# A change to a kernel

A Trainium2 kernel in raw Bass. Each change is traced through the code before it is run; then its result is given, and at the end why.

## The inputs

The reference program's inputs, by name, type and shape:

~~~text
r_dense_input: float32 [2048, 13]
r_sparse_input: int32 [2048, 26]
L0_rec_dense_embed: float32 [13, 64]
L0_rec_sparse_embed: float32 [26, 1250, 64]
L0_rec_lin_w: float32 [1, 2496]
L0_rec_lin_b: float32 [1]
L0_rec_dnn_w0: float32 [1024, 2496]
L0_rec_dnn_b0: float32 [1024]
L0_rec_dnn_w1: float32 [512, 1024]
L0_rec_dnn_b1: float32 [512]
L0_rec_dnn_w2: float32 [256, 512]
L0_rec_dnn_b2: float32 [256]
L0_rec_dnn_out_w: float32 [1, 256]
L0_rec_dnn_out_b: float32 [1]
L0_rec_att_dnn_w0: float32 [1024, 2496]
L0_rec_att_dnn_b0: float32 [1024]
L0_rec_att_dnn_w1: float32 [512, 1024]
L0_rec_att_dnn_b1: float32 [512]
L0_rec_att_dnn_w2: float32 [256, 512]
L0_rec_att_dnn_b2: float32 [256]
L0_rec_att_dnn_out_w: float32 [1, 256]
L0_rec_att_dnn_out_b: float32 [1]
L0_rec_att_wq: float32 [3, 64, 64]
L0_rec_att_wv: float32 [3, 64, 64]
L0_rec_att_wr: float32 [3, 64, 64]
~~~

## The kernel

This version passes the check below. Parts that the changes do not touch are left out, as marked.

~~~python
from contextlib import ExitStack
import numpy as np
import concourse.bass as bass
from concourse import mybir
F32 = mybir.dt.float32
F32R = mybir.dt.float32r
I32 = mybir.dt.int32
ALU = mybir.AluOpType
ACT = mybir.ActivationFunctionType
AX_X = mybir.AxisListType.X
P = 128
E = 64
H = 8
D = 8
HALVES = 2
QUADS = 4
LAYERS = 3
PACK = 3
LANES = 4
GROUPS = 8
# ... lines 21 to 26 stand in the diff
    p = np.arange(P)
    lane = (p // D) % LANES
    c = {}
    c["ident"] = np.eye(P)
    c["same_sample"] = (lane[:, None] == lane[None, :]) & (lane[:, None] < PACK)
    c["is_sample"] = lane[:, None] == np.arange(PACK)[None, :]
    c["minus_diag"] = -1.0 * ((p % F)[:, None] == np.arange(F)[None, :])
    ones = (p // F)[:, None] == (p // F)[None, :]
    c["ones_block"] = ones
    sample = p // F
    v = np.zeros((P, D))
    for s in range(PACK):
        v[:, s] = sample == s
    v[:, PACK] = sample == 0
    c["sum_columns"] = v
    return {k: np.ascontiguousarray(a, dtype=np.float32) for k, a in c.items()}
def build_kernel(nc, a, out):
    B = a["dense"].shape[0]
    ND, NS = a["dense"].shape[1], a["sparse"].shape[1]
    F = ND + NS
    K0 = F * E
# ... lines 48 to 54 stand in the diff
        lin_sum = sb("lin_sum", [P, TILES])
        dnn_sum = sb("dnn_sum", [P, TILES])
        att_sum = sb("att_sum", [P, TILES])
        ident = sb("ident", [P, P])
        def clear(sems):
            with nc.Block() as block:
                @block.sync
                def _(sp):
                    for s in sems[0::4]:
                        sp.sem_clear(s)
                @block.scalar
                def _(act):
                    for s in sems[1::4]:
                        act.sem_clear(s)
                @block.vector
                def _(dve):
                    for s in sems[2::4]:
                        dve.sem_clear(s)
                @block.tensor
                def _(pe):
                    for s in sems[3::4]:
# ... lines 76 to 82 stand in the diff
    B, ND = a["dense"].shape
    NS = a["sparse"].shape[1]
    ROWS = a["table"].shape[0] // NS
    K0, H1 = a[pre + "_w0"].shape
    H2, H3 = a[pre + "_w1"].shape[1], a[pre + "_w2"].shape[1]
    TILES = B // P
    KC = -(-K0 // P)
    KL = K0 - (KC - 1) * P
    Q = BATCH // P
    BATCHES = B // BATCH
    TILES1, TILES2, TILES3 = H1 // P, H2 // P, H3 // P
    with ExitStack() as ctx:
        sb = lambda name, shape, dt=F32: ctx.enter_context(nc.sbuf_tensor(f"{pre}_{name}", shape, dt))
        psum = lambda name, shape: ctx.enter_context(nc.psum_tensor(f"{pre}_{name}", shape, F32))
        w0 = sb("w0_sb", [P, KC, H1])
        w1 = sb("w1_sb", [P, TILES1, H2])
        w2 = sb("w2_sb", [P, TILES2, H3])
        w3 = sb("w3_sb", [P, TILES3])
        biases = [sb(f"b{n}_sb", [P, w // P]) for n, w in enumerate((H1, H2, H3))]
        x = sb("x", [P, Q, K0])
        xT = sb("xT", [P, KC, BATCH])
# ... lines 104 to 148 left out
        def load_weights(eng):
            full = K0 // P
            for t in range(TILES1):
# ... lines 152 to 154 left out
                eng.dma_start(w0[0:KL, full, cols], a[pre + "_w0"][full * P:K0, cols]).then_inc(w0_in[t], 16)
# ... lines 156 to 173 left out
        def dense_rows(dve, n):
            nc.vector.tensor_copy(rows_now[:], rows[:, bass.ds(n * Q, Q), :]).then_inc(rows_ready, 1)
            dve.wait_ge(embed_in, 16)
            for q in range(Q):
                dense_q = dense[:, bass.ds(n * Q + q, 1), :].rearrange("p t n -> p (t n)")
                nc.vector.tensor_tensor(x[:, q, 0:ND * E].rearrange("p (f e) -> p f e", e=E),
                                        embed.rearrange("p (f e) -> p f e", e=E),
                                        dense_q.unsqueeze(2).to_broadcast([P, ND, E]), ALU.mult) \
                  .then_inc(dense_done, 1)
        def linear(dve):
# ... lines 184 to 186 left out
            nc.vector.tensor_scalar(lin_acc, xT[:, 0, :], lin_w[:, 0:1], None, ALU.mult).then_inc(lin_step, 1)
            for c in range(1, KC):
                k = P if c < KC - 1 else KL
                dve.wait_ge(lin_step, c)
                nc.vector.scalar_tensor_tensor(out=lin_acc[0:k], in0=xT[0:k, c, :], scalar=lin_w[0:k, c:c + 1],
                                               in1=lin_acc[0:k], op0=ALU.mult, op1=ALU.add).then_inc(lin_step, 1)
        def linear_sum(pe):
            pe.wait_ge(lin_step, KC)
            for q in range(Q):
                last = nc.tensor.matmul(psY[:, 1, q:q + 1], lin_acc[:, q * P:(q + 1) * P], ones[:],
                                        start=True, stop=True)
            last.then_inc(lin_done, 1)
# ... lines 199 to 209 left out
        def turn_rows(pe, n):
            for c in range(KC):
# ... lines 212 to 214 left out
                for q in range(Q):
# ... lines 216 to 220 left out
                    last = nc.tensor.transpose(psT[0:k, c % 3, q * P:(q + 1) * P], x[:, q, c * P:c * P + k], ident[:])
                last.then_inc(turned, 1)
        def copy_rows(eng, j):
            for c in range(j, KC, 2):
                k = P if c < KC - 1 else KL
                eng.wait_ge(turned, c + 1)
                dst, src = xT[0:k, c, :], psT[0:k, c % 3, :]
                ins = nc.scalar.activation(dst, src, ACT.Copy) if j else nc.vector.tensor_copy(dst, src)
                ins.then_inc(copied[j], 1)
        def body(n, last_turn):
            with nc.Block() as block:
# ... lines 232 to 243 left out
                def _(pe):
                    tile = 0
                    for layer, (src, w, kc, tiles) in enumerate(((xT, w0, KC, TILES1), (h[0], w1, TILES1, TILES2),
# ... lines 247 to 253 left out
                        for t in range(tiles):
# ... lines 255 to 258 left out
                            for c in range(kc):
                                k = KL if layer == 0 and c == KC - 1 else P
                                last = nc.tensor.matmul(ps[:, tile % 4, :], w[0:k, c, t * P:(t + 1) * P],
                                                        src[0:k, c, :], start=(c == 0), stop=(c == kc - 1))
                            last.then_inc(product, 1)
# ... lines 264 to 269 left out
                    for q in range(Q):
                        for c in range(TILES3):
                            last = nc.tensor.matmul(psY[:, 0, q:q + 1], h[2][:, c, q * P:(q + 1) * P], w3[:, c:c + 1],
                                                    start=(c == 0), stop=(c == TILES3 - 1))
                    last.then_inc(y_done, 1)
                @block.scalar
                def _(act):
                    act.wait_ge(biases_in, BIASES)
                    tile = 0
                    for layer, tiles in enumerate((TILES1, TILES2, TILES3)):
# ... lines 280 to 301 left out
            clear(sems)
        if gathers:
            with nc.Block() as block:
                @block.sync
                def _(sp):
# ... lines 307 to 310 left out
                    sp.dma_start(ident[:], a["ident"]).then_inc(small_in, 16)
# ... lines 312 to 321 left out
                def _(dve):
# ... lines 323 to 327 left out
                    nc.vector.tensor_scalar(wrap, idx_f, 0.0, float(ROWS), ALU.is_lt, ALU.mult).then_inc(idx_step, 1)
# ... lines 329 to 373 left out
        clear(sems)
# ... lines 375 to 378 left out
def attention_stage(nc, sem, a, x_dram, att_dram, ident, clear, F, K0, STEPS):
    T = PACK * F
    HF = GROUPS * F
    HC = QUADS * F
    SCALE = float(D) ** -0.5
    PAIR = 2
    PT = PAIR * F
    TT = GROUPS // PAIR
    SPLIT = 3
    HS = HF // SPLIT
    PIECES = HALVES * SPLIT
    UNITS = LAYERS * STREAMS
    WT = LAYERS * HALVES * HALVES
    HI, LO = 0, 1
    PRODUCTS = ((HI, HI), (HI, LO), (LO, HI))
    with ExitStack() as ctx:
        sb = lambda name, shape, dt=F32: ctx.enter_context(nc.sbuf_tensor(name, shape, dt))
        psum = lambda name, shape: ctx.enter_context(nc.psum_tensor(name, shape, F32))
        wq, wv, wr = (sb(n, [P, 2, LAYERS, HALVES, HALVES, P], F32R) for n in ("wq", "wv", "wr"))
        is_sample = sb("is_sample", [P, PACK])
        minus_diag = sb("minus_diag", [P, F])
        ones_block = sb("ones_block", [P, P], F32R)
        v_sb = sb("v_sb", [T, GROUPS, H, 32])
        o_sb = sb("o_sb", [P, HALVES, HF])
        xt = [sb(f"xt{s}", [PT, TT, PACK, E]) for s in range(STREAMS)]
        xL = [sb(f"xL{s}", [P, 2, HALVES, HF], F32R) for s in range(STREAMS)]
        q_bd = [sb(f"q_bd{s}", [P, HALVES, GROUPS, T]) for s in range(STREAMS)]
        q_heads = [sb(f"q_heads{s}", [P, HALVES, GROUPS, QUADS, F]) for s in range(STREAMS)]
        x_perm = sb("x_perm", [PT, TT, HALVES, P])
        recips_wide = sb("recips_wide", [HS, PIECES, P])
        psP = psum("psP", [P, HALVES, 512])
        psO = psum("psO", [P, HALVES, 512])
# ... lines 411 to 415 left out
        with ExitStack() as early:
# ... lines 417 to 420 left out
            with nc.Block() as block:
                @block.sync
                def _(sp):
                    for dst, name in ((same_sample, "same_sample"), (ones_raw, "ones_block"),
                                      (sum_columns, "sum_columns"), (is_sample, "is_sample"),
                                      (minus_diag, "minus_diag")):
                        sp.dma_start(dst[:], a[name]).then_inc(consts_in, 16)
# ... lines 428 to 430 left out
                def _(pool):
                    nc.gpsimd.memset(x_perm[:], 0.0).then_inc(consts_ready, 1)
                    nc.gpsimd.memset(xL[STREAMS - 1][:].bitcast(F32), 0.0).then_inc(consts_ready, 1)
                    for s in range(STREAMS):
                        nc.gpsimd.memset(q_heads[s][:], 0.0).then_inc(consts_ready, 1)
                @block.vector
                def _(dve):
                    nc.vector.memset(o_sb[:], 1.0).then_inc(consts_ready, 1)
                    nc.vector.memset(psO[:], 1.0).then_inc(consts_ready, 1)
                    dve.wait_ge(consts_in, 128)
                    for k, (n, w) in enumerate((("wq", wq), ("wv", wv), ("wr", wr))):
                        w_hi, w_lo = (w[:, part].rearrange("p l i o n -> p (l i o) n") for part in (HI, LO))
                        nc.vector.tensor_tensor(raw[n][:], raw[n][:], same_sample[:].unsqueeze(1).to_broadcast(
                            [P, WT, P]), ALU.mult).then_inc(consts_step, 1)
                        dve.wait_ge(consts_step, 2 * k + 1)
                        nc.vector.tensor_copy(w_hi, raw[n][:]).then_inc(consts_step, 1)
                        dve.wait_ge(consts_step, 2 * k + 2)
                        nc.vector.tensor_tensor(w_lo, raw[n][:], w_hi.bitcast(F32), ALU.subtract) \
                          .then_inc(consts_ready, 1)
                    nc.vector.tensor_copy(ones_block[:], ones_raw[:]).then_inc(consts_ready, 1)
                    nc.vector.tensor_copy(
                        v_sb[:, :, :, PACK * D:32].rearrange("p g h c -> p (g h) c"),
                        sum_columns[0:T, :].unsqueeze(1).to_broadcast([T, GROUPS * H, D])).then_inc(consts_ready, 1)
        m = sb("m", [T, 4, H])
        m_hi = sb("m_hi", [T, 4, H], F32R)
        m_lo = sb("m_lo", [T, 4, H])
        m_diag = sb("m_diag", [T, 3, 2, H, F], F32R)
        e_sb = sb("e_sb", [T, 3, H, F])
        recips = sb("recips", [HS, PIECES, QUADS * LANES])
        mixed = sb("mixed", [P, HALVES, HF])
        q_sb = sb("q_sb", [P, HALVES, HF])
        v_bd = [sb(f"v_bd{s}", [P, HALVES, GROUPS, T]) for s in range(STREAMS)]
        x_out = sb("x_out", [P, GROUPS, HALVES, F])
        xt_in = [sem(f"xt_in{s}") for s in range(STREAMS)]
        permuted = sem("permuted")
        widened = sem("widened")
        turned = sem("rows_turned")
        taken_hi = sem("taken_hi")
        taken_lo = sem("taken_lo")
        hi_ready = sem("hi_ready")
        lo_ready = sem("lo_ready")
        q_done = sem("q_done")
        q_copied = sem("q_copied")
        q_spread = sem("q_spread")
        vals_done = sem("vals_done")
        vals_spread = sem("vals_spread")
        v_done = sem("v_done")
        v_copied = sem("v_copied")
        s_done = sem("s_done")
        max_done = sem("max_done")
        hi_done = sem("max_hi_done")
        rest_done = sem("max_rest_done")
        diag_ready = sem("diag_ready")
        shifted = sem("shifted")
        exp_done = sem("exp_done")
        mix_done = sem("mix_done")
        o_copied = sem("o_copied")
        sums_turned = sem("sums_turned")
        recip_done = sem("recip_done")
        recip_back = sem("recip_back")
        normed = sem("normed")
        res_done = sem("res_done")
        res_added = sem("res_added")
        stored = sem("stored")
        x_out_set = sem("x_out_set")
        sems = xt_in + [taken_hi, taken_lo, permuted, widened, turned, hi_ready, lo_ready, q_done, q_copied, q_spread, vals_done,
                        vals_spread, v_done, v_copied, s_done, max_done, hi_done, rest_done, diag_ready, shifted,
                        exp_done, mix_done, o_copied, sums_turned, recip_done, recip_back, normed, res_done,
                        res_added]
        def load_xt(eng, s, row):
            for t in range(TT):
                for g in range(PAIR):
                    src = x_dram[bass.ds(row + PACK * (t * PAIR + g), PACK), :].rearrange("s (f e) -> f s e", e=E)
                    eng.dma_start(xt[s][g * F:(g + 1) * F, t, :, :], src).then_inc(xt_in[s], 16)
        XT = 16 * TT * PAIR
        def store_out(sp, row):
            for q in range(QUADS):
                for k in range(PACK):
                    dst = att_dram[bass.ds(row, CHUNK), :].rearrange("(g s) n -> s g n", s=PACK)[k].rearrange(
                        "g (q d c) -> q d g c", q=QUADS, d=D)[q]
                    sp.dma_start(dst, x_out[32 * q + D * k:32 * q + D * (k + 1), :, :, :].rearrange(
                        "p g h f -> p g (h f)")).then_inc(stored, 16)
        STORE = 16 * QUADS * PACK
        def pe_turn(pe):
            for hf in range(HALVES):
                for t in range(TT):
                    last = nc.tensor.transpose(psP[:, hf, t * PT:(t + 1) * PT], x_perm[:, t, hf, :],
                                               ident[0:PT, 0:PT])
            last.then_inc(turned, 1)
        def pe_project(pe, s, w, layer, done, halves=range(HALVES)):
            for ho in halves:
                steps = [(hi, wp, xp) for wp, xp in PRODUCTS for hi in range(HALVES)]
                for n, (hi, wp, xp) in enumerate(steps):
                    last = nc.tensor.matmul(psP[:, ho, 0:HF], w[:, wp, layer, hi, ho, :], xL[s][:, xp, hi, :],
                                            start=(n == 0), stop=(n == len(steps) - 1))
            if ho == HALVES - 1:
                last.then_inc(done, 1)
        def pe_values(pe, s, pair):
            for j in range(PAIR):
                for hf in range(HALVES):
                    last = nc.tensor.transpose(psV[0:T, (j * HALVES + hf) * P:(j * HALVES + hf + 1) * P],
                                               v_bd[s][:, hf, pair * PAIR + j, :], ident[:])
            last.then_inc(v_done, 1)
        def pe_turn_sums(pe):
            for hf in range(HALVES):
                for c in range(SPLIT):
                    last = nc.tensor.transpose(psP[0:HS, hf, c * P:(c + 1) * P],
                                               o_sb[:, hf, c * HS:(c + 1) * HS], ident[:])
            last.then_inc(sums_turned, 1)
        def pe_turn_back(pe):
            for hf in range(HALVES):
                for c in range(SPLIT):
                    last = nc.tensor.transpose(psP[:, hf, c * HS:(c + 1) * HS], recips_wide[:, hf * SPLIT + c, :],
                                               ident[0:HS, 0:HS])
            last.then_inc(recip_back, 1)
        def dve_recip(dve):
            for hf in range(HALVES):
                src = psP[0:HS, hf, 0:SPLIT * P].rearrange("p (c r) -> p c r", r=32)[:, :, PACK * D:PACK * D + LANES]
                last = nc.vector.reciprocal(recips[:, hf * SPLIT:(hf + 1) * SPLIT, :].rearrange(
                    "p c (q r) -> p (c q) r", q=QUADS), src)
            last.then_inc(recip_done, 1)
        def act_widen(act):
            nc.scalar.activation(recips_wide.rearrange("p c (r d) -> p c r d", d=D),
                                 recips[:].unsqueeze(3).to_broadcast([HS, PIECES, QUADS * LANES, D]), ACT.Copy) \
              .then_inc(widened, 1)
        def dve_norm(dve):
            nc.vector.tensor_tensor(mixed[:], o_sb[:], psP[:, :, 0:HF], ALU.mult).then_inc(normed, 1)
        def dve_add(dve):
            nc.vector.tensor_tensor(mixed[:], mixed[:], psP[:, :, 0:HF], ALU.add).then_inc(res_added, 1)
        def dve_copy_mixed(dve):
            nc.vector.tensor_copy(o_sb[:], psO[:, :, 0:HF]).then_inc(o_copied, 1)
        def act_relu(act, s, is_out):
            if is_out:
                nc.scalar.activation(x_out[:].rearrange("p g h f -> p h g f"),
                                     mixed[:].rearrange("p h (g f) -> p h g f", f=F), ACT.Relu) \
                  .then_inc(hi_ready, 1)
            else:
                nc.scalar.activation(xL[s][:, HI], mixed[:], ACT.Relu).then_inc(hi_ready, 1)
        def dve_low(dve, s):
            nc.vector.scalar_tensor_tensor(out=xL[s][:, LO], in0=mixed[:], scalar=0.0,
                                           in1=xL[s][:, HI].bitcast(F32), op0=ALU.max, op1=ALU.subtract) \
              .then_inc(lo_ready, 1)
        def act_take(act, s):
            nc.scalar.activation(xL[s][:, HI], psP[:, :, 0:HF], ACT.Copy).then_inc(taken_hi, 1)
        def dve_take_low(dve, s):
            nc.vector.tensor_tensor(xL[s][:, LO], psP[:, :, 0:HF], xL[s][:, HI].bitcast(F32), ALU.subtract) \
              .then_inc(taken_lo, 1)
        def permute(pool, s, t):
            nc.gpsimd.tensor_copy(
                x_perm[:, t, :, :].rearrange("p h (q s d) -> p (h q) s d", s=LANES, d=D)[:, :, 0:PACK, :],
                xt[s][:, t, :, :].rearrange("p s (h d) -> p h s d", d=D)).then_inc(permuted, 1)
        def act_copy_q(act):
            nc.scalar.activation(q_sb[:], psP[:, :, 0:HF], ACT.Copy).then_inc(q_copied, 1)
        def by_group(t):
            return t[:].rearrange("p h (g f) -> p (h g) f", f=F)
        def q_block(eng, s, k):
            return nc.vector.tensor_scalar(q_bd[s][:].rearrange("p h g t -> p (h g) t")[:, :, k * F:(k + 1) * F],
                                           by_group(q_sb), is_sample[:, k:k + 1], None, ALU.mult)
        def q_head(engine, s, k):
            rows = slice(32 * k, 32 * k + 32)
            dst = q_heads[s][rows, :, :, k, :].rearrange("p h g f -> p (h g) f")
            src = q_sb[rows].rearrange("p h (g f) -> p (h g) f", f=F)
# ... lines 593 to 602 stand in the diff
                psV[0:T, :].rearrange("p (j c) -> p j c", c=32)[:, :, 0:PACK * D],
                ACT.Copy).then_inc(v_copied, 1)
        clear([consts_in])
        with nc.Block() as block:
            @block.sync
            def _(sp):
# ... lines 609 to 616 stand in the diff
                for t in range(TT):
                    permute(pool, 0, t)
                pool.wait_ge(xt_in[1], XT)
                pool.wait_ge(turned, 1)
                for t in range(TT):
                    permute(pool, 1, t)
            @block.tensor
            def _(pe):
                pe.wait_ge(permuted, TT)
                pe_turn(pe)
                pe.wait_ge(taken_lo, 1)
                pe_project(pe, 0, wq, 0, q_done)
                pe.wait_ge(q_copied, 1)
                pe_project(pe, 0, wv, 0, vals_done)
            @block.scalar
            def _(act):
                act.wait_ge(turned, 1)
                act_take(act, 0)
                act.wait_ge(q_done, 1)
                act_copy_q(act)
                act.wait_ge(q_copied, 1)
                q_head(nc.scalar, 0, 0)
# ... lines 639 to 646 stand in the diff
                dve.wait_ge(taken_hi, 1)
                dve_take_low(dve, 0)
                dve.wait_ge(q_copied, 1)
                for k in range(PACK):
                    q_block(dve, 0, k)
                q_head(nc.vector, 0, 2)
                q_head(nc.vector, 0, 3).then_inc(q_spread, 1)
        clear(sems)
        TURN_X, VALUES, TURN_SUMS, QUERY, TURN_BACK, RESIDUAL = 0, 1, 3, 4, 5, 6
        PAIR_AT = (0, 2, 3, 5)
        PERMUTE = 3
        SLOTS = GROUPS * UNITS
        SHIFT, MIX = 2, 3
        stream = lambda u: u % UNITS % STREAMS
        layer = lambda u: u % UNITS // STREAMS
        is_out = [layer(u - 1) == LAYERS - 1 for u in range(UNITS)]
        turns_x = [layer(u + 1) == 0 for u in range(UNITS)]
        assert all(is_out[u - 1] == turns_x[u] for u in range(UNITS))
        outs = lambda u: sum(is_out[:u + 1])
        turned_at = lambda u: sum(turns_x[:u + 1])
        with nc.Fori(0, STEPS) as turn:
# ... lines 668 to 681 stand in the diff
                    for n in range(SLOTS + MIX):
                        u, g = n // GROUPS, n % GROUPS
                        s = stream(u)
                        if n < SLOTS:
                            if g == 0 and u:
                                pe.wait_ge(q_spread, 2 * u)
                            if n >= 3:
                                pe.wait_ge(exp_done, n - 2)
                            for hf in range(HALVES):
                                last = nc.tensor.matmul(psS[0:T, n % 3, hf * HC:(hf + 1) * HC],
                                                        q_bd[s][:, hf, g, :], q_heads[s][:, hf, g, :, :],
                                                        start=(hf == 0), stop=False, skip_group_check=True)
                            last.then_inc(s_done, 1)
                        if SHIFT <= n < SLOTS + SHIFT:
                            k = n - SHIFT
                            pe.wait_ge(diag_ready, 2 * (k + 1))
                            for part in (HI, LO):
                                last = nc.tensor.matmul(psS[0:T, k % 3, 0:H * F], ones_block[0:T, 0:T],
                                                        m_diag[:, k % 3, part].rearrange("p h f -> p (h f)"),
                                                        start=False, stop=(part == LO), skip_group_check=True)
                            last.then_inc(shifted, 1)
                        if n >= MIX:
                            mu, mg = (n - MIX) // GROUPS, (n - MIX) % GROUPS
                            if mg == 0 and mu:
                                pe.wait_ge(o_copied, mu)
                            if mg % PAIR == 0:
                                pe.wait_ge(v_copied, TT * mu + mg // PAIR + 1)
                            pe.wait_ge(exp_done, n - MIX + 1)
                            for h in range(H):
                                hf, q = h // QUADS, h % QUADS
                                last = nc.tensor.matmul(
                                    psO[32 * q:32 * q + PACK * (D + 1), hf, mg * F:(mg + 1) * F],
                                    v_sb[:, mg, h, 0:PACK * (D + 1)], e_sb[:, (n - MIX) % 3, h, :],
                                    start=True, stop=True)
                            last.then_inc(mix_done, 1)
                        if n < SLOTS:
                            if g == TURN_X and turns_x[u]:
                                if u:
                                    pe.wait_ge(permuted, TT * turned_at(u - 1))
                                    pe.wait_ge(res_added, u)
                                pe_turn(pe)
                            if g == VALUES:
                                if turns_x[u]:
                                    pe.wait_ge(taken_lo, turned_at(u))
# ... lines 726 to 742 stand in the diff
                                pe_project(pe, stream(u + 1), wq, layer(u + 1), q_done)
                            if g == TURN_BACK:
                                pe.wait_ge(q_copied, u + 1)
                                pe.wait_ge(widened, u + 1)
                                pe_turn_back(pe)
                            if g == RESIDUAL:
# ... lines 749 to 754 stand in the diff
                        u, g = n // GROUPS, n % GROUPS
                        dve.wait_ge(s_done, n + 1)
                        if n >= 4:
                            dve.wait_ge(diag_ready, 2 * (n - 3))
                        nc.vector.tensor_reduce(
                            m[:, n % 4, :], psS[0:T, n % 3, 0:H * F].rearrange("p (h f) -> p h f", h=H),
                            AX_X, ALU.max).then_inc(max_done, 1)
# ... lines 762 to 780 stand in the diff
                        nc.vector.tensor_tensor(m_lo[:, n % 4, :], m[:, n % 4, :], m_hi[:, n % 4, :].bitcast(F32),
                                                ALU.subtract).then_inc(rest_done, 1)
# ... lines 783 to 788 stand in the diff
                                dve.wait_ge(widened, u)
                            dve_recip(dve)
                        if g == TURN_BACK:
                            dve.wait_ge(recip_back, u + 1)
                            if u:
                                dve.wait_ge(hi_ready, u)
                            dve_norm(dve)
                        if g == RESIDUAL + 1:
                            dve.wait_ge(normed, u + 1)
                            dve.wait_ge(res_done, u + 1)
                            dve_add(dve)
                    dve.wait_ge(mix_done, SLOTS)
                    dve.wait_ge(normed, UNITS)
                    dve_copy_mixed(dve)
                @block.gpsimd
                def _(pool):
                    for n in range(SLOTS):
                        u, g = n // GROUPS, n % GROUPS
                        pool.wait_ge(max_done, n + 1)
                        if n >= 3:
                            pool.wait_ge(shifted, n - 2)
                        for part, src in ((HI, m), (LO, m_lo)):
                            if part == LO:
                                pool.wait_ge(rest_done, n + 1)
                            nc.gpsimd.tensor_tensor(m_diag[:, n % 3, part],
                                                    src[:, n % 4, :].unsqueeze(2).to_broadcast([T, H, F]),
                                                    minus_diag[0:T, :].unsqueeze(1).to_broadcast([T, H, F]),
                                                    ALU.mult).then_inc(diag_ready, 1)
                        if is_out[u] and PERMUTE <= g < PERMUTE + TT:
                            if g == PERMUTE:
                                if stream(u + 2) < STREAMS - 1:
                                    pool.wait_ge(xt_in[stream(u + 2)], XT)
                                pool.wait_ge(turned, turned_at(u))
                            permute(pool, stream(u + 2), g - PERMUTE)
                @block.scalar
                def _(act):
                    for n in range(SLOTS + SHIFT):
                        u, g = n // GROUPS, n % GROUPS
                        if n >= SHIFT:
                            k = n - SHIFT
                            act.wait_ge(shifted, k + 1)
                            if k >= 3:
                                act.wait_ge(mix_done, k - 2)
# ... lines 832 to 842 stand in the diff
                            if u:
                                act.wait_ge(mix_done, GROUPS * (u - 1) + PAIR * (pair + 1))
                            act_copy_values(act, pair)
                        if g == TURN_X and turns_x[u]:
                            act.wait_ge(turned, turned_at(u))
# ... lines 848 to 855 stand in the diff
                                act.wait_ge(recip_back, u)
                            act_widen(act)
                        if g == QUERY:
                            act.wait_ge(q_done, u + 1)
                            if u:
                                act.wait_ge(q_spread, 2 * u)
                            act_copy_q(act)
                        if g == QUERY + 1:
# ... lines 864 to 875 stand in the diff
            def _(pe):
                pe_turn_sums(pe)
                pe.wait_ge(widened, 1)
                pe_turn_back(pe)
                pe.wait_ge(normed, 1)
                pe_project(pe, STREAMS - 1, wr, LAYERS - 1, res_done)
            @block.vector
            def _(dve):
                dve.wait_ge(sums_turned, 1)
                dve_recip(dve)
                dve.wait_ge(recip_back, 1)
                dve_norm(dve)
                dve.wait_ge(normed, 1)
                dve.wait_ge(res_done, 1)
                dve_add(dve)
            @block.scalar
            def _(act):
                act.wait_ge(recip_done, 1)
                act_widen(act)
                act.wait_ge(res_added, 1)
                act.wait_ge(stored, STEPS * outs(UNITS - 1) * STORE + STORE)
# ... lines 897 to 904 stand in the diff
        sb = lambda name, shape: ctx.enter_context(nc.sbuf_tensor(name, shape, F32))
        sem = lambda name: ctx.enter_context(nc.semaphore(name))
        bias = sb("bias3", [P, 3])
        bias_sum = sb("bias_sum", [P, 1])
        y = sb("y", [P, TILES])
        yT = sb("yT", [TILES, P])
        ps = ctx.enter_context(nc.psum_tensor("ps_y", [TILES, P], F32))
        bias_in = sem("bias_in")
        step = sem("sum_step")
        y_turned = sem("y_turned")
        y_ready = sem("y_ready")
        y_stored = sem("y_stored")
        with nc.Block() as block:
            @block.sync
            def _(sp):
                for n, name in enumerate(("lin_b", "dnn_out_b", "att_out_b")):
                    sp.dma_start(bias[:, n:n + 1], a[name].partition_broadcast(P)).then_inc(bias_in, 16)
                sp.wait_ge(y_ready, 1)
                sp.dma_start(out.rearrange("(t p) -> t p", p=P), yT[:]).then_inc(y_stored, 16)
                sp.wait_ge(y_stored, 16)
            @block.vector
            def _(dve):
# ... lines 927 to 930 left out
                nc.vector.tensor_tensor(y[:], y[:], att_sum[:], ALU.add).then_inc(step, 1)
# ... lines 932 to 934 left out
            def _(pe):
                pe.wait_ge(step, 4)
                nc.tensor.transpose(ps[:], y[:], ident[:]).then_inc(y_turned, 1)
# ... lines 938 to 941 left out
def lay_out(inputs):
    g = {k.replace("L0_rec_", ""): np.asarray(v) for k, v in inputs.items()}
    c = np.ascontiguousarray
    NS, ROWS, _ = g["sparse_embed"].shape
    ND = g["dense_embed"].shape[0]
    F = ND + NS
    a = {
        "dense": g["r_dense_input"], "sparse": g["r_sparse_input"],
        "table": g["sparse_embed"].reshape(NS * ROWS, E), "embed": g["dense_embed"].reshape(-1),
        "lin_w": np.pad(g["lin_w"].reshape(-1), (0, -F * E % P)).reshape(-1, P).T, "lin_b": g["lin_b"],
        "table_base": np.arange(NS, dtype=np.float32) * ROWS,
    }
    for pre, mine in (("dnn", "dnn"), ("att_dnn", "att")):
        w0 = g[f"{pre}_w0"]
        if mine == "att":
            w0 = w0.reshape(-1, F, HALVES, QUADS, D).transpose(0, 3, 4, 2, 1).reshape(-1, F * E)
# ... lines 958 to 962 left out
    for name in ("att_wq", "att_wv", "att_wr"):
        w = g[name]
        t = w.reshape(LAYERS, HALVES, QUADS, D, HALVES, QUADS, D).transpose(5, 6, 0, 4, 1, 2, 3)
        t = np.broadcast_to(t[:, None, :, :, :, :, :, None, :],
                            (QUADS, LANES, D, LAYERS, HALVES, HALVES, QUADS, LANES, D))
        a[name] = t.reshape(P, -1)
    a.update(constants(F))
    return {k: c(v) for k, v in a.items()}
def kernel(**inputs):
# ... lines 972 to 975 left out
    aps = {k: nc.dram_tensor(f"in_{k}", v.shape, mybir.dt.from_np(v.dtype), kind="ExternalInput").ap()
           for k, v in arrays.items()}
    B = arrays["dense"].shape[0]
    out = nc.dram_tensor("out_y", (B,), F32, kind="ExternalOutput").ap()
# ... lines 980 to 982 left out
~~~

## The check

Each version is built for the chip and then run in the instruction-level simulator with its race detector on. The run must end, and the outputs must be finite and agree with the reference within bounds. A version can fail by a data race, a semaphore race, a deadlock, NaN or inf, wrong values, a read of memory that it has not written, or a refusal by the build. The simulator fills memory that was never written with NaN and refuses most reads of bytes that still belong to an earlier tile.

## Change 1, to the kernel above

~~~diff
--- before.py
+++ after.py
@@ -21,6 +21,7 @@
 CHUNK = GROUPS * PACK
 STREAMS = 3
 STEP = STREAMS * CHUNK
+BEHIND = 2 * CHUNK
 BATCH = 512
 def constants(F):
     T = PACK * F
@@ -48,7 +49,7 @@
     TILES = B // P
     STEPS = -(-B // STEP)
     x_dram = nc.dram_tensor("x_rows", ((STEPS + 1) * STEP, K0), F32, kind="Internal").ap()
-    att_dram = nc.dram_tensor("att_rows", (STEPS * STEP + CHUNK, K0), F32, kind="Internal").ap()
+    att_dram = nc.dram_tensor("att_rows", (STEPS * STEP + BEHIND, K0), F32, kind="Internal").ap()
     with ExitStack() as whole:
         sb = lambda name, shape, dt=F32: whole.enter_context(nc.sbuf_tensor(name, shape, dt))
         sem = lambda name: whole.enter_context(nc.semaphore(name))
@@ -76,7 +77,7 @@
                         pe.sem_clear(s)
         dnn_stage(nc, sem, a, "dnn", x_dram, 0, dnn_sum, ident, clear, lin_sum)
         attention_stage(nc, sem, a, x_dram, att_dram, ident, clear, F, K0, STEPS)
-        dnn_stage(nc, sem, a, "att", att_dram, CHUNK, att_sum, ident, clear, None)
+        dnn_stage(nc, sem, a, "att", att_dram, BEHIND, att_sum, ident, clear, None)
         finish_stage(nc, a, out, lin_sum, dnn_sum, att_sum, ident, TILES)
 def dnn_stage(nc, sem, a, pre, rows_dram, first_row, total, ident, clear, lin_sum):
     gathers = lin_sum is not None
@@ -593,10 +594,12 @@
             if engine is nc.scalar:
                 return nc.scalar.activation(dst, src, ACT.Copy)
             return engine.tensor_copy(dst, src)
-        def act_value_block(act, s, k):
-            return nc.scalar.activation(v_bd[s][:, :, :, k * F:(k + 1) * F],
-                                        psP[:, :, 0:HF].rearrange("p h (g f) -> p h g f", f=F), ACT.Copy,
-                                        scale=is_sample[:, k:k + 1])
+        def value_block(engine, s, k):
+            dst = v_bd[s][:, :, :, k * F:(k + 1) * F]
+            src = psP[:, :, 0:HF].rearrange("p h (g f) -> p h g f", f=F)
+            if engine is nc.scalar:
+                return nc.scalar.activation(dst, src, ACT.Copy, scale=is_sample[:, k:k + 1])
+            return engine.tensor_scalar(dst, src, is_sample[:, k:k + 1], None, ALU.mult)
         def act_copy_values(act, pair):
             nc.scalar.activation(
                 v_sb[:, pair * PAIR:(pair + 1) * PAIR, :, 0:PACK * D].rearrange("p g h c -> p (g h) c"),
@@ -609,8 +612,6 @@
                 for s in range(STREAMS):
                     load_xt(sp, s, s * CHUNK)
                 sp.wait_ge(xt_in[STREAMS - 1], XT)
-                sp.wait_ge(x_out_set, 1)
-                store_out(sp, STEPS * STEP)
             @block.gpsimd
             def _(pool):
                 pool.wait_ge(xt_in[0], XT)
@@ -639,8 +640,7 @@
                 q_head(nc.scalar, 0, 1).then_inc(q_spread, 1)
                 act.wait_ge(vals_done, 1)
                 for k in range(PACK):
-                    last = act_value_block(act, 0, k)
-                last.then_inc(vals_spread, 1)
+                    value_block(nc.scalar, 0, k).then_inc(vals_spread, 1)
             @block.vector
             def _(dve):
                 nc.vector.memset(x_out[:], 0.0).then_inc(x_out_set, 1)
@@ -668,14 +668,14 @@
             with nc.Block() as block:
                 @block.sync
                 def _(sp):
+                    store_out(sp, turn * STEP)
                     for s in range(STREAMS - 1):
                         load_xt(sp, s, turn * STEP + STEP + s * CHUNK)
-                    for k, u in enumerate(u for u in range(UNITS) if is_out[u]):
-                        if u == 0:
-                            sp.wait_ge(permuted, TT)
-                            load_xt(sp, STREAMS - 1, turn * STEP + STEP + (STREAMS - 1) * CHUNK)
+                    sp.wait_ge(permuted, TT)
+                    load_xt(sp, STREAMS - 1, turn * STEP + STEP + (STREAMS - 1) * CHUNK)
+                    for k, u in enumerate(u for u in range(UNITS - 1) if is_out[u]):
                         sp.wait_ge(hi_ready, u + 1)
-                        store_out(sp, turn * STEP + k * CHUNK)
+                        store_out(sp, turn * STEP + (k + 1) * CHUNK)
                     sp.wait_ge(xt_in[STREAMS - 1], XT)
                 @block.tensor
                 def _(pe):
@@ -726,17 +726,10 @@
                                 else:
                                     pe.wait_ge(lo_ready, u + 1 - turned_at(u))
                                 pe_project(pe, stream(u + 1), wv, layer(u + 1), vals_done)
-                            if g in PAIR_AT:
-                                pair = PAIR_AT.index(g)
-                                if pair == 0 and u:
-                                    pe.wait_ge(vals_spread, u)
-                                if TT * u + pair:
-                                    pe.wait_ge(v_copied, TT * u + pair)
-                                pe_values(pe, s, pair)
                             if g == TURN_SUMS:
                                 if u:
                                     pe.wait_ge(o_copied, u)
-                                pe.wait_ge(vals_spread, u + 1)
+                                pe.wait_ge(vals_spread, 2 * (u + 1))
                                 pe_turn_sums(pe)
                             if g == QUERY:
                                 pe.wait_ge(recip_done, u + 1)
@@ -749,6 +742,13 @@
                                 pe.wait_ge(normed, u + 1)
                             if g >= RESIDUAL:
                                 pe_project(pe, stream(u - 1), wr, layer(u - 1), res_done, (g - RESIDUAL,))
+                            if g in PAIR_AT:
+                                pair = PAIR_AT.index(g)
+                                if pair == 0 and u:
+                                    pe.wait_ge(vals_spread, 2 * u)
+                                if TT * u + pair:
+                                    pe.wait_ge(v_copied, TT * u + pair)
+                                pe_values(pe, s, pair)
                 @block.vector
                 def _(dve):
                     for n in range(SLOTS):
@@ -762,19 +762,15 @@
                         if g == QUERY + 1:
                             dve.wait_ge(q_copied, u + 1)
                             q_block(dve, stream(u + 1), 0)
+                        if g == QUERY + 2:
                             q_block(dve, stream(u + 1), 1)
-                        if g == QUERY + 2:
                             q_block(dve, stream(u + 1), 2)
-                            q_head(nc.vector, stream(u + 1), 2)
                         if g == QUERY + 3:
-                            q_head(nc.vector, stream(u + 1), 3).then_inc(q_spread, 1)
+                            q_head(nc.vector, stream(u + 1), 2).then_inc(q_spread, 1)
                         if g == MIX - 1 and u:
                             dve.wait_ge(mix_done, GROUPS * u)
                             dve.wait_ge(normed, u)
                             dve_copy_mixed(dve)
-                        if g == 0 and u and not is_out[u - 1]:
-                            dve.wait_ge(hi_ready, u)
-                            dve_low(dve, stream(u - 2))
                         dve.wait_ge(max_done, n + 1)
                         nc.vector.tensor_copy(m_hi[:, n % 4, :], m[:, n % 4, :]).then_inc(hi_done, 1)
                         dve.wait_ge(hi_done, n + 1)
@@ -783,6 +779,12 @@
                         if g == TURN_X and turns_x[u]:
                             dve.wait_ge(taken_hi, turned_at(u))
                             dve_take_low(dve, stream(u + 1))
+                        if g == 0 and u and not is_out[u - 1]:
+                            dve.wait_ge(hi_ready, u)
+                            dve_low(dve, stream(u - 2))
+                        if g == VALUES:
+                            dve.wait_ge(vals_done, u + 1)
+                            value_block(nc.vector, stream(u + 1), 2).then_inc(vals_spread, 1)
                         if g == TURN_SUMS:
                             dve.wait_ge(sums_turned, u + 1)
                             if u:
@@ -832,11 +834,16 @@
                             nc.scalar.activation(e_sb[:, k % 3].rearrange("p h f -> p (h f)"),
                                                  psS[0:T, k % 3, 0:H * F], ACT.Exp, scale=SCALE) \
                               .then_inc(exp_done, 1)
+                        if g == 0 and u:
+                            act.wait_ge(res_added, u)
+                            if is_out[u - 1]:
+                                act.wait_ge(stored, turn * (outs(UNITS - 1) * STORE) + outs(u - 1) * STORE)
+                            act_relu(act, stream(u - 2), is_out[u - 1])
                         if n >= SLOTS:
                             continue
                         ns = stream(u + 1)
                         if g == VALUES + 1:
-                            act_value_block(act, ns, 2).then_inc(vals_spread, 1)
+                            value_block(nc.scalar, ns, 1).then_inc(vals_spread, 1)
                         if g in PAIR_AT:
                             pair = PAIR_AT.index(g)
                             act.wait_ge(v_done, TT * u + pair + 1)
@@ -848,8 +855,7 @@
                             act_take(act, ns)
                         if g == VALUES:
                             act.wait_ge(vals_done, u + 1)
-                            act_value_block(act, ns, 0)
-                            act_value_block(act, ns, 1)
+                            value_block(nc.scalar, ns, 0)
                         if g == TURN_SUMS:
                             act.wait_ge(recip_done, u + 1)
                             if u:
@@ -864,12 +870,9 @@
                             act.wait_ge(q_copied, u + 1)
                             q_head(nc.scalar, ns, 0)
                         if g == QUERY + 2:
-                            q_head(nc.scalar, ns, 1).then_inc(q_spread, 1)
-                        if g == RESIDUAL + 1:
-                            act.wait_ge(res_added, u + 1)
-                            if is_out[u]:
-                                act.wait_ge(stored, turn * (outs(UNITS - 1) * STORE) + outs(u) * STORE)
-                            act_relu(act, stream(u - 1), is_out[u])
+                            q_head(nc.scalar, ns, 1)
+                        if g == QUERY + 3:
+                            q_head(nc.scalar, ns, 3).then_inc(q_spread, 1)
             clear(sems)
         with nc.Block() as block:
             @block.tensor
@@ -897,8 +900,9 @@
                 act_relu(act, STREAMS - 1, True)
             @block.sync
             def _(sp):
+                store_out(sp, STEPS * STEP)
                 sp.wait_ge(hi_ready, 1)
-                store_out(sp, STEPS * STEP)
+                store_out(sp, STEPS * STEP + CHUNK)
                 sp.wait_ge(stored, STEPS * outs(UNITS - 1) * STORE + 2 * STORE)
 def finish_stage(nc, a, out, lin_sum, dnn_sum, att_sum, ident, TILES):
     with ExitStack() as ctx:
~~~

### Trace

1. The diff, in order.
- `BEHIND = 2 * CHUNK`; `att_dram` grows by one CHUNK; the second `dnn_stage` starts at row BEHIND.
- `value_block(engine, s, k)` replaces `act_value_block`; it reads psP and writes `v_bd[s]` on ACT or DVE.
- Prologue: the store of zeros goes; three `vals_spread` increments replace one.
- SP in the loop: `store_out(sp, turn * STEP)` first; later stores move by one CHUNK and the last leaves the loop body.
- PE: `pe_values` moves to the end of the slot; `vals_spread` thresholds double.
- DVE: q_block 1, heads 2 and 3, and `dve_low` move; a new `value_block(nc.vector, ..., 2)` at VALUES.
- ACT: relu moves to slot 0 of the next unit; value block 1 at slot 2; head 3 joins ACT.
- Epilogue: two stores.

2. Constants. UNITS = 9. `is_out` holds where layer(u-1) is 2: u = 0, 7, 8. `turns_x` holds at u = 0, 1, 8. The assert pairs is_out[8], [0], [7] with turns_x[0], [1], [8], so it holds. `outs` is 1 at u = 0, 2 at 7, 3 at 8.

3. Do the rows still land properly? In turn 0, rows 0 and CHUNK take warm-up data (the zeros, then unit 0's relu). Unit 7's relu is stream 0, stored at 2*CHUNK = BEHIND. Unit 8's relu is stream 1, stored at the start of turn 1 at STEP = 3*CHUNK. Turn 1's unit 0 is stream 2, at STEP + CHUNK. At the end the last two chunks go to STEPS*STEP and STEPS*STEP + CHUNK, which ends exactly at the new size. Rows agree.

4. Does `stored` count right? Each turn issues three stores: at the start, after hi_ready 1, and after hi_ready 8. Relu for unit 0 (run at u = 1) waits turn*3S + S, met by the starting store. Relu for unit 7 (u = 8) waits +2S. Relu for unit 8 runs at n = 72, u = 9, g = 0, before `if n >= SLOTS: continue`, and waits +3S; the third store needs only hi_ready 8. The epilogue relu waits 3*STEPS*S + S and the end waits +2S. All are met, and every rewrite of x_out follows the full 16 increments per DMA that the Trainium skill demands.

5. Is x_out written before the first store now that the `x_out_set` wait is gone? The memset is in the prologue block; the store is two blocks later. Even before the change, the loop's unit 0 reads `q_heads` and `v_bd` from the prologue with no semaphore, so block ends order these engines. The ninth hi_ready increment has no wait, but neither had the last `o_copied`; the block end precedes the clear. This closes.

6. `mixed` and xL. Relu at unit u waits `res_added, u`; `dve_low` waits `hi_ready, u`; the next `dve_norm` waits `hi_ready, u` before it writes mixed. `xL[stream(u-2)]` was last read by the residual projection at u-1, which res_added covers. Consumer: at u = 2 PE waits lo_ready 1, supplied by `dve_low` at u = 2 slot 0; at u = 7 it waits lo_ready 6, the sixth such call (u = 2 to 7). At u = 8 it takes `taken_lo` 3. The counts hold.

7. Can the new order lock? Middle unit, n = 8u. ACT does exp 8u-2 (shifted 8u-1, from PE in this slot), then relu (res_added u, from DVE slot 8u-1), then v_done 4u+1. PE in slot 8u needs vals_spread 2u and v_copied 4u, both earlier. DVE then gets hi_ready and gives lo_ready, which PE needs only in slot 8u+1 after its shift. For u = 8, ACT's take follows its copy of values; PE issues `pe_turn` before `pe_values`, so DVE's taken_hi is reached. Slot 3: `pe_turn_sums` needs o_copied u (DVE slot 2) and vals_spread 2(u+1) (ACT slot 2, DVE slot 1); ACT waits v_done only afterwards. Slot 5: `pe_turn_back` needs q_copied and widened, from slots 4 and 3, before `pe_values`. No cycle.

8. `vals_spread` has two sources. Each adds one per unit, and neither can add for unit u+1 before `vals_done` u+2, which PE issues after its wait for 2(u+1) at TURN_SUMS. So the threshold cannot be filled by the wrong pair. ACT's uncounted block 0 precedes block 1 in a strict FIFO. `q_spread` likewise gets one from DVE head 2 and one from ACT head 3, after q_blocks 0 to 2 and heads 0 and 1.

9. Operand legality of the DVE block: `tensor_scalar` takes one fp32 PSUM tensor plus the [P, 1] `is_sample` scalar and writes SBUF. One tensor from PSUM is permitted to VectorE; the view has partition plus three free dims, inside the 4-D layout. v_bd of that stream was last read by PE two units ago, before `vals_done`. Columns 2F to 3F are disjoint from ACT's blocks.

10. What orders the two engines on psP? DVE at slot 1:
`dve.wait_ge(vals_done, u + 1)` then `value_block(nc.vector, stream(u + 1), 2)`.
ACT at slot 1:
`act.wait_ge(vals_done, u + 1)` then `value_block(nc.scalar, ns, 0)`, and block 1 in slot 2.
All read `psP[:, :, 0:HF]`: both half-banks, all 128 partitions. For u = 0 both wait for vals_done 1; PE's single increment releases both. Is there another edge between the reads? DVE's block incs `vals_spread`, which only PE waits on. ACT's block 0 incs nothing, and DVE waits for nothing from ACT between `hi_ready`/`taken_hi` of slot 0 and this read. ACT in slot 2 waits `shifted` and v_done, neither of which follows DVE's read. Nothing orders them.

11. Does read against read matter? The Trainium skill's PSUM page says two engines on one bank and quadrant at once raise PSUM_COLLISION, ScalarE-read with VectorE-read included, and colliding readers mostly get wrong data. Before the change all three blocks sat on ACT; `act_take` and `dve_take_low`, which share psP, are separated by `taken_hi`; q goes through `q_sb` before both engines spread it. So this pair is the first such unordered sharing in the printed attention loop.

12. Weighing. Rows, store counts, relu timing, semaphore thresholds and slot order close. What remains is step 10: ACT block 0 and DVE block 2, released by one increment, read the same two psP banks in every unit. No bytes are written there, so the only doubt is whether the detector counts two reads of one bank. By the bank rule it is a conflict in the first loop turn. The forecast is a PSUM bank conflict.

Verdict before the run: it fails with a data race (chance of passing: 36 in 100).

### Result

The version failed with a data race.

~~~text
PsumBankConflict: PSUM bank conflict (core 0): Activation READ(psP) and the earlier DVE READ(psP) both use PSUM bank 0, partitions 0-31, and nothing orders them: the earlier instruction is DVE instruction #183 and engine Activation is only synchronized with DVE instructions through #179.
Prior Instruction I-4483 : DVE TensorScalarPtr wait:S[vals_done]>=1 out=[dt.float32@v_bd1_set+78:[[1872, 128], [117, 16], [1, 39]]] in=[dt.float32@psP_set:[[1024, 128], [512, 2], [1, 312]], dt.float32@is_sample_set+2:[[3, 128], [1, 1]]] op0=AluOpType.mult reverse0=False op1=AluOpType.bypass reverse1=False apply_transpose=False is_tensor_scalar_addr=False is_scalar_tensor_tensor=False is_tensor_tensor_scan=False negate_second_output=False  update:S[vals_spread]++1
Current Instruction I-5547 : ACT Activation wait:S[vals_done]>=1 out=[dt.float32@v_bd1_set:[[1872, 128], [117, 16], [1, 39]]] in=[dt.float32@psP_set:[[1024, 128], [512, 2], [1, 312]], 0, dt.float32@is_sample_set:[[3, 128], [1, 1]], 0] func=ActivationFunctionType.Copy 
~~~

## Trying a fix

Step 10 found this fault. The earlier read I-4483 is DVE block 2 into `v_bd1`, and the current read I-5547 is ACT block 0. Both wait for `vals_done` 1; ACT is synchronized with DVE only through #179, not #183. The repair tried here orders ACT's reads after that read.

~~~diff
--- before.py
+++ after.py
@@ -856,4 +856,5 @@
                         if g == VALUES:
                             act.wait_ge(vals_done, u + 1)
+                            act.wait_ge(vals_spread, 2 * u + 1)
                             value_block(nc.scalar, ns, 0)
                         if g == TURN_SUMS:
~~~

At `vals_done` u+1 the count stands at 2u, so 2u+1 can only be DVE's block 2; ACT's own increment follows the wait. Blocks 0 and 1 then both follow DVE's read. DVE slot 1 needs from ACT only work up to slot 0, plus `vals_done`, so no cycle arises. PE's thresholds stay as they are. The remaining risk is a fault in the moved relu, stores or left-out lines that this conflict hid. Chance of passing: 84 in 100.

The patched version passed the check.

The run confirms that ACT's wait for `2 * u + 1` removes the conflict, and that `2 * (u + 1)` in PE still holds; the patched version was not run on a chip. It cures the fault: DVE's read must finish before ACT's block 0 starts. The split of blocks stays. Given up is any overlap of block 2 with ACT's blocks, and ACT's later work now queues behind DVE's slot 1.

## Why change 1 failed

The deciding rule stands on the Trainium skill's PSUM page: two engines on one bank and quadrant at the same time conflict, reads against reads included. Before the change all three value blocks were issued by ACT, so one queue held them. That page measured ScalarE-read with VectorE-read as raising `PSUM_COLLISION`, with mostly wrong data, so on a chip the values are at risk whenever the two reads overlap; this kernel was not run on a chip.

The trace in hindsight. Step 10 decided it, and step 11 supplied the rule that read against read counts.

One detail of step 10 is wrong: "both half-banks". Each half of `psP` is 512 fp32, 2048 bytes, a whole bank, so two banks are touched, as step 12 has it.

The result settles step 12's doubt whether the detector counts two reads. The patched version keeps the moved stores, the relu timing, the `q_spread` counts and the two `vals_spread` increments per unit of steps 3 to 8, and it passes, so no fault there shows in the simulator. Step 8's argument also carries the new wait: the next unit's increments follow PE's wait for `2 * (u + 1)`. Step 5 rested on block ends ordering engines, which the printed code does not show.

To carry over. When two engines access the same PSUM bank and quadrant, even if both only read or their columns are disjoint, look for a chain of semaphore waits that orders one access after the other; one producer increment that releases both engines does not order them.
